# A change to a kernel

A Trainium2 kernel in raw Bass. Each change is traced through the code before it is run; then its result is given, and at the end why.

## The inputs

From the reference program:

~~~python
kernel_name = 'mk_gps_d2_gnn_r8_07d691'
~~~

The reference program's inputs, by name, type and shape:

~~~text
x: float32 [2000, 256]
src: int32 [64000]
dst: int32 [64000]
edge_attr_128: float32 [64000, 128]
edge_attr_16: float32 [64000, 16]
edge_attr_4: float32 [64000, 4]
edge_weight: float32 [64000]
L0_gnn_w1: float32 [256, 64]
L0_gnn_b1: float32 [64]
L0_gnn_kw1: float32 [128, 32]
L0_gnn_kb1: float32 [32]
L0_gnn_kw2: float32 [32, 4160]
L0_gnn_kb2: float32 [4160]
L0_gnn_w2: float32 [64, 256]
L0_gnn_b2: float32 [256]
L0_gnn_g_in: float32 [256]
L0_gnn_be_in: float32 [256]
L0_gnn_m_in: float32 [256]
L0_gnn_v_in: float32 [256]
L0_gnn_g_msg: float32 [64]
L0_gnn_be_msg: float32 [64]
L0_gnn_m_msg: float32 [64]
L0_gnn_v_msg: float32 [64]
L0_gnn_g_upd: float32 [64]
L0_gnn_be_upd: float32 [64]
L0_gnn_m_upd: float32 [64]
L0_gnn_v_upd: float32 [64]
L0_gnn_g_out: float32 [256]
L0_gnn_be_out: float32 [256]
L0_gnn_m_out: float32 [256]
L0_gnn_v_out: float32 [256]
L0_mix_w_qkv: float32 [256, 768]
L0_mix_b_qkv: float32 [768]
L0_mix_kln_g: float32 [32]
L0_mix_kln_b: float32 [32]
L0_mix_vln_g: float32 [32]
L0_mix_vln_b: float32 [32]
L0_mix_w1: float32 [256, 256]
L0_mix_b1: float32 [256]
L0_mix_w2: float32 [256, 256]
L0_mix_b2: float32 [256]
L0_ffn_weight: float32 [256, 256]
L0_ffn_bias: float32 [256]
L1_gnn_W_up0: float32 [64, 64]
L1_gnn_W_up1: float32 [64, 64]
L1_gnn_M1: float32 [16, 64]
L1_gnn_M2: float32 [64, 64]
L1_gnn_M3: float32 [64, 64]
L1_gnn_M4: float32 [64, 256]
L1_gnn_W_lin0: float32 [64, 64]
L1_gnn_W_lin1: float32 [64, 64]
L1_gnn_Wsc0: float32 [64, 64]
L1_gnn_Wsc1: float32 [64, 64]
L1_gnn_Wc0: float32 [64, 5]
L1_gnn_Wc1: float32 [64, 4]
L1_gnn_WB0: float32 [64, 64]
L1_gnn_WB1: float32 [64, 64]
L1_gnn_gamma0: float32 [64]
L1_gnn_beta0: float32 [64]
L1_gnn_gamma1: float32 [64]
L1_mix_Wqkv: float32 [1536, 256]
L1_mix_Wout: float32 [256, 512]
L1_mix_bout: float32 [256]
L1_ffn_attention_mask: float32 [8, 1, 1, 512]
L1_ffn_wr: float32 [256, 1]
L1_ffn_br: float32 [1]
L1_ffn_w1: float32 [256, 1024]
L1_ffn_b1: float32 [1024]
L1_ffn_w2: float32 [1024, 256]
L1_ffn_b2: float32 [256]
~~~

## The kernel

This version passes the check below. Parts that the changes do not touch are left out, as marked.

~~~python
from contextlib import ExitStack
import concourse.bass as bass
from concourse import mybir
F32 = mybir.dt.float32
I32 = mybir.dt.int32
F32R = mybir.dt.float32r
BF16 = mybir.dt.bfloat16
ALU = mybir.AluOpType
ACT = mybir.ActivationFunctionType
AX = mybir.AxisListType
P = 128
N, D, E = 2000, 256, 64000
NT = (N + P - 1) // P
NPAD = NT * P
# ... lines 15 to 18 left out
H = 64
# ... lines 20 to 25 left out
CH = H + 1 + KH
# ... lines 27 to 38 left out
RBS = ROUNDS + 1
OCT = 8 * P
NSLOT = 3
TQ = 6
# ... lines 43 to 50 stand in the diff
SEL = N // 2 - 1
class Area:
    def __init__(self, tensor, start, end):
        self.tensor, self.at, self.end = tensor, start, end
    def take(self, n):
        a = self.at
        self.at += n
        assert self.at <= self.end, (self.at, self.end)
        return self.tensor[:, a:a + n]
def build(nc, A, out):
    ctx = ExitStack()
    with ctx:
        def sb(name, cols, dt=F32, parts=P):
            return ctx.enter_context(nc.sbuf_tensor(name, [parts, cols], dt))
        def sem(name):
            return ctx.enter_context(nc.semaphore(name))
        arena = sb("arena", ARENA)
        ring = sb("ring", RING)
        XT = sb("XT", 2 * NPAD)[:, :].rearrange("p (k n) -> p k n", k=2)
# ... lines 70 to 81 left out
        ps = ctx.enter_context(nc.psum_tensor("ps", [P, 8, 512], F32))
        sm = Area(small, 0, SMALL)
        ident = sm.take(P)
        iota8 = sm.take(WIN)
        st = sm.take(NT * 6).rearrange("p (t s) -> p t s", s=6)
        mv = sm.take(NT * 2).rearrange("p (t s) -> p t s", s=2)
        var = sm.take(NT)
        std = sm.take(NT)
        rs = sm.take(NT)
# ... lines 91 to 94 left out
        ones = sm.take(P)
# ... lines 96 to 105 left out
        boc = sm.take(2)
        bvec = sm.take(2)
        l1v = sm.take(6).rearrange("p (v c) -> p v c", v=3)
        mvo = sm.take(4).rearrange("p (k s) -> p k s", k=2)
        sto = sm.take(2 * 4 * 6).rearrange("p (k c s) -> p k c s", k=2, c=4)
        ss = sm.take(2)
        nrm = sm.take(2)
        osc = sm.take(2)
        obi = sm.take(2)
        brc = sm.take(1)
        fb1 = sm.take(8)
        wcol = sm.take(NT)
        cnt3 = sm.take(3 * NT).rearrange("p (c t) -> p c t", c=3)
        mw = sm.take(NT)
# ... lines 120 to 125 stand in the diff
            return arena[:, off:off + k * NPAD].rearrange("p (k n) -> p k n", k=k)
        YT = cols(0)
        ROW = rows(4096)
        YROW = rows(8192)
        LT = cols(12288)
        H1T = LT
        MO = cols(4096)
        MT = arena[0:H, 16384:16384 + NPAD]
        EA = arena[:, 8192:9728].rearrange("p (g e) -> p g e", g=3)
        KC = arena[:, 9728:11264].rearrange("p (b g c) -> p b g c", b=3, c=32)
# ... lines 136 to 152 left out
        AFT = r0.take(2 * 160).rearrange("p (b e) -> p b e", b=2)
# ... lines 154 to 185 left out
        acc1 = arena[:, 4096:4096 + NA * NPAD].rearrange("p (h n) -> p h n", h=NA)
        a3 = Area(arena, 4096 + NA * NPAD, 23552)
        G1 = a3.take(NSLOT * 4 * D).rearrange("p (g s c) -> p g s c", g=NSLOT, s=4)
        Q = a3.take(2 * 4 * 8 * H).rearrange("p (g s c) -> p g s c", g=2, s=4)
        EV = a3.take(2 * 9 * H).rearrange("p (g b c) -> p g b c", g=2, c=H)
        SS = a3.take(3 * 8 * 32).rearrange("p (o s k w) -> p o s k w", o=3, s=8, k=4)
        OH = a3.take(8 * WIN).rearrange("p (s w) -> p s w", s=8)
        a3b = Area(arena, 26752, 29824)
        R1 = a3b.take(OCT // 2)
        R2 = a3b.take(OCT // 2)
        R3 = a3b.take(OCT // 2)
# ... lines 197 to 214 stand in the diff
        fb2 = r4.take(256)
        fw1 = ring[:, 0:2048].rearrange("p (k c) -> p k c", k=2)
        fw2 = r4.take(2048).rearrange("p (m c) -> p m c", m=8)
        OUTR = XT.rearrange("p k n -> p (k n)").rearrange("p (t d) -> p t d", d=D)
        junk = XT[:, 0, 0:N]
        mtab = nc.dram_tensor("mtab", [NPAD, H], F32, kind="Internal").ap()
        utab = nc.dram_tensor("utab", [NPAD, D], F32, kind="Internal").ap()
        lod = nc.dram_tensor("lod", [ET], F32, kind="Internal").ap()
        S = {n: sem(n) for n in (
            "s_zero", "s_idx", "s_const", "s_x", "s_w0", "s_lod", "s_lo", "s_npass", "s_dve", "s_span",
            "s_bnvar", "s_bnstd", "s_bn", "s_lt", "s_msg", "s_mt", "s_mtr", "s_mrow", "s_mtab",
            "s_wc", "s_kv", "s_kvc", "s_mx", "s_vstd", "s_kvt", "s_kvm", "s_A", "s_Am",
            "s_G", "s_Gm", "s_bv", "s_bvm", "s_h1", "s_h1e", "s_mm", "s_moe", "s_mo",
            "s_e", "s_relu", "s_tr", "s_rc", "s_mask", "s_seg", "s_oc", "s_aff", "s_ae", "s_con", "s_conc",
            "s_rmw", "s_step", "s_base",
            "s_u", "s_ue", "s_o0", "s_w1", "s_ff", "s_up", "s_upr", "s_utab", "s_w4", "s_fw1",
# ... lines 231 to 239 stand in the diff
        rbl = [sem(f"rbl{k}") for k in range(3)]
        g1l = [sem(f"g1l{k}") for k in range(NSLOT)]
        block = ctx.enter_context(nc.Block())
        NLOAD = {}
        def fills(n, of, slots):
            return len(range(n % slots, of, slots))
        turned = ps[:, 5, 0:32 * NA]
        pick = ident.rearrange("p (t k w) -> p k t w", t=4, k=4)
        def sums(t):
            return turned.rearrange("p (h w) -> p h w", h=NA)[:, :, WIN * t:WIN * t + WIN]
# ... lines 250 to 255 left out
        def _(sp):
# ... lines 257 to 286 left out
            sp.dma_start(LO[:, :], lod.rearrange("(a n) -> a n", a=1).broadcast_to([P, ET])).then_inc(S["s_lo"], 16)
# ... lines 288 to 290 left out
            sp.wait_ge(colT[0], 8)
# ... lines 292 to 298 left out
            sp.wait_ge(S["s_ue"], 4)
            for d_, n_ in ((wkv1.rearrange("p k c -> p (k c)"), "wkv1"), (wq1.rearrange("p k c -> p (k c)"), "wq1"),
                           (woT.rearrange("p k c -> p (k c)"), "woT"), (bu.rearrange("p k c -> p (k c)"), "bu"),
# ... lines 302 to 309 stand in the diff
            sp.dma_start(shv.rearrange("p t k -> p (t k)"), A["sh"]).then_inc(S["s_utab"], 16)
            sp.wait_ge(S["s_upr"], 8)
            sp.dma_start(utab.rearrange("(t p) h -> p t h", p=P), UPR).then_inc(S["s_utab"], 16)
# ... lines 313 to 333 left out
        def _(pool):
# ... lines 335 to 345 left out
            with pool.Fori(0, npass) as j:
                for n in range(NQ):
                    pool.wait_ge(S["s_prod"], j * NQ + n + 1)
                    pool.sem_inc(S["s_step"], 1)
                    for k in range(4):
# ... lines 351 to 354 left out
                        else:
                            pool.dma_start(G1[0:1, n % NSLOT, k, 0:H], mtab[0:1, :]).then_inc(g1l[n % NSLOT], 16)
        @block.scalar
        def _(act):
            def rows_and_std(v):
                if v:
                    for i in range(NT // 2):
                        act.wait_ge(rowT[v], i + 1)
                        act.activation(ROW[:, 2 * i:2 * i + 2, :].rearrange("p t d -> p (t d)"),
                                       ps[:, 4 + i % 4, :], ACT.Copy).then_inc(row[v], 1)
                act.wait_ge(lnvar[v], 1)
                act.activation(std, var, ACT.Sqrt).then_inc(lnstd[v], 1)
            def cols_out(v):
                for i in range(NT // 2):
                    c, k = divmod(i, 2)
                    act.wait_ge(colT[v], i + 1)
                    act.activation(YT[:, k, 512 * c:512 * c + 512], ps[:, i % 4, :], ACT.Copy).then_inc(col[v], 1)
            act.wait_ge(S["s_bnvar"], 1)
            act.activation(bns, bnt, ACT.Sqrt).then_inc(S["s_bnstd"], 1)
            rows_and_std(0)
            cols_out(0)
            act.wait_ge(col[0], 8)
            act.wait_ge(S["s_bn"], 1)
            for k in range(2):
                act.activation(LT[:, k, :], YT[:, k, :], ACT.Relu, bias=bnb[:, k:k + 1],
                               scale=bns[:, k:k + 1]).then_inc(S["s_lt"], 1)
            for c in range(4):
                act.wait_ge(S["s_msg"], c + 1)
                act.activation(MT[:, 512 * c:512 * c + 512], ps[0:H, c, :], ACT.Relu, bias=bnb[0:H, 2:3],
                               scale=bns[0:H, 2:3]).then_inc(S["s_mt"], 1)
# ... lines 385 to 389 left out
            act.wait_ge(S["s_w0"], 16 * NLOAD["s_w0"])
            npass = vload(act)
            def relu(j, n):
                act.wait_ge(S["s_e"], j * QT + n + 2)
                act.wait_ge(S["s_tr"], j * QT + max(n - 2, -1) + 2)
                act.activation(RT[:, n % 2, :], ps[:, 0, 0:P], ACT.Relu, bias=kb1c[:, 0:1]).then_inc(S["s_relu"], 1)
            def edges(j, n):
                act.wait_ge(S["s_tr"], j * QT + n + 2)
                act.wait_ge(S["s_seg"], j * QT + max(n - 4, -1) + 2)
                act.activation(MR[:, n % 4, :, H + 1:], ps[:, 1, 0:P].rearrange("p (t q) -> p t q", t=4),
                               ACT.Copy).then_inc(S["s_rc"], 1)
            def affine(j, n):
                act.wait_ge(S["s_aff"], j * XT_ + n + 2)
                ins = None
                if n < QT:
                    ins = act.activation(AF[:, n % 2, :], ps[:, 4, 0:CH], ACT.Copy)
                if n >= 2:
# ... lines 407 to 409 left out
                    ins = act.activation(AFT[0:CH, b % 2, 32 * k:32 * k + 32].rearrange("p (t w) -> p t w", t=4),
# ... lines 411 to 424 left out
            def mix(j, n):
# ... lines 426 to 437 left out
                if n in H1AT:
# ... lines 439 to 443 left out
                    act.activation(H1T[:, o, 512 * c:512 * c + 512], ps[:, 6 + i % 2, :], ACT.Gelu,
                                   bias=bvec[:, o:o + 1]).then_inc(S["s_h1e"], 1)
                if n in MOAT:
# ... lines 447 to 449 left out
                    act.activation(MO[:, o, 512 * c:512 * c + 512], ps[:, 6 + i % 2, :], ACT.Identity,
                                   bias=b2c[:, o:o + 1]).then_inc(S["s_moe"], 1)
# ... lines 452 to 464 left out
            for c in range(4):
                act.wait_ge(S["s_u"], c + 1)
                act.activation(U[half_of(c), NCH * c:NCH * (c + 1)], ps[half_of(c), c, 0:NCH], ACT.Relu,
                               bias=bnb[half_of(c), 3:4], scale=bns[half_of(c), 3:4]).then_inc(S["s_ue"], 1)
# ... lines 469 to 472 left out
            for i in range(NT // 2):
                act.wait_ge(S["s_up"], i + 1)
                act.activation(UPR[:, 2 * i:2 * i + 2, :].rearrange("p t d -> p (t d)"), ps[:, 4 + i % 4, :],
                               ACT.Copy).then_inc(S["s_upr"], 1)
# ... lines 477 to 480 left out
            def collect(j, n, par):
# ... lines 482 to 486 left out
                act.activation(EV[:, par, 5:8:2, :], sg[:, 4:5, :].broadcast_to([P, 2, H]), ACT.Copy).then_inc(S["s_ev"], 1)
# ... lines 488 to 492 left out
            def mix1(j, n):
# ... lines 494 to 503 left out
                if t < NT and f == 4:
                    act.wait_ge(S["s_vnf"], c + 1)
                    act.activation(VS1[:, 0, :], VS1[:, 0, :], ACT.Sqrt).then_inc(S["s_v1std"], 1)
                if t < NT and f == 5:
                    act.wait_ge(S["s_rk1"], c + 1)
                    act.wait_ge(S["s_kvt1"], c + 1)
                    for h in range(8):
                        v = act.activation(VN1[:, 64 * h:64 * h + 64], ps[:, 6, 64 * h:64 * h + 64], ACT.Identity,
                                           scale=VS1[:, 0, h:h + 1])
# ... lines 513 to 519 left out
                if n == HEAD + 4:
                    act.wait_ge(S["s_G1"], j + 1)
                    act.activation(GM1.rearrange("p g c -> p (g c)"), ps[:, 6, :], ACT.Copy).then_inc(S["s_Gm1"], 1)
            act.memzero(acc1[:, 3:NA, :]).then_inc(S["s_acc1"], 1)
            act.sem_inc(S["s_ev"], 2)
            act.sem_inc(S["s_v1n"], 1)
            with act.Fori(0, npass) as j:
# ... lines 527 to 529 left out
                for o in range(NO):
                    silu(j, o + 1, 1)
                    collect(j, 2 * o, 0)
                    mix1(j, 2 * o)
                    silu(j, o + 1, 2)
# ... lines 535 to 569 stand in the diff
                pe.wait_ge(xtd[v], 1)
                for i in range(NT // 2):
                    if v == 3:
                        pe.wait_ge(xtd[v], i // 2 + 1)
                    if i >= 4:
                        pe.wait_ge(row[v], i - 3)
                    for t in range(2):
                        for k in range(2):
                            tr = pe.transpose(ps[:, 4 + i % 4, t * D + k * P:t * D + (k + 1) * P],
                                              XT[:, k, (2 * i + t) * P:(2 * i + t + 1) * P], ident)
                    tr.then_inc(rowT[v], 1)
            def to_cols(v):
                for i in range(NT // 2):
                    c, k = divmod(i, 2)
                    pe.wait_ge(lny[v], 4 * c + 4)
                    if i >= 4:
                        pe.wait_ge(col[v], i - 3)
                    for t in range(4):
                        tr = pe.transpose(ps[:, i % 4, t * P:(t + 1) * P], YROW[:, 4 * c + t, k * P:(k + 1) * P], ident)
                    tr.then_inc(colT[v], 1)
            pe.wait_ge(S["s_const"], 16 * NLOAD["s_const"])
            pe.wait_ge(S["s_idx"], 32)
            pe.wait_ge(S["s_span"], 1)
            pe.transpose(ps[0:1, 7, 0:125], span[0:125, 0:1], ident[0:125, 0:125]).then_inc(S["s_span"], 1)
# ... lines 594 to 600 left out
            for i in range(2):
                pe.wait_ge(S["s_mt"], 2 * i + 2)
                for t in range(8):
                    n = 8 * i + t
                    tr = pe.transpose(ps[:, 4 + i, t * H:(t + 1) * H], MT[:, n * P:(n + 1) * P], ident[0:H, 0:H])
                tr.then_inc(S["s_mtr"], 1)
            pe.wait_ge(S["s_w0"], 16 * NLOAD["s_w0"])
# ... lines 608 to 621 left out
            def edge_rows(j, n):
# ... lines 623 to 625 left out
                pe.transpose(ps[:, 1, 0:P], RT[:, n % 2, :], ident).then_inc(S["s_tr"], 1)
            def affine(j, n, part):
                if part == 0:
                    pe.wait_ge(S["s_ae"], j * XT_ + n + 1)
                    if n >= 2:
                        tr = pe.transpose(ps[0:CH, 4, P:2 * P], AF[:, n % 2, :], ident)
                        if n >= QT:
                            tr.then_inc(S["s_aff"], 1)
# ... lines 634 to 779 left out
            def layer(j, o, layer_, par=0, rbn=0, after=True):
# ... lines 781 to 788 left out
                for h in range(2):
                    for g in range(2):
                        hs = slice(h * H, h * H + k)
# ... lines 792 to 794 left out
            def weights(j, n, quad, octet):
# ... lines 796 to 798 left out
                for a in range(2):
                    c = (2 * quad + a) * P
                    for h in range(2):
                        hs = slice(h * H, (h + 1) * H)
# ... lines 803 to 812 left out
            def turn(j, n, par):
                pe.wait_ge(S["s_ev"], j * NQ + n + 3)
                pe.wait_ge(S["s_rmw1"], j * 4 * (NQ + 2) + 4 * (n + 2) + 1)
                for m, (b, k) in enumerate(((7, 3), (5, 2), (4, 1), (0, 0), (2, 0))):
                    tr = pe.matmul(turned[:, 32 * m:32 * m + 32], EV[:, par, b:b + 2, :].rearrange("p b c -> p (b c)"),
                                   pick[:, k, :, :], start=True, stop=True)
                tr.then_inc(S["s_turn"], 1)
            def mix1(j, n):
# ... lines 821 to 831 left out
                if 1 <= t <= NT and f == 1:
                    pe.wait_ge(S["s_v1n"], c + 1)
                    r = P if t < NT else LAST
                    for g in range(4):
                        mm = pe.matmul(ps[:, 7, g * P:(g + 1) * P], VN1[0:r, g * P:(g + 1) * P],
                                       K1[(t - 1) % 2][0:r, g * P:(g + 1) * P], start=(t == 1 and g == 0), stop=(t == NT),
                                       skip_group_check=True)
# ... lines 839 to 863 left out
            with pe.Fori(0, npass) as j:
# ... lines 865 to 881 left out
                turn(j, NQ - 1, 1)
                pe.wait_ge(S["s_silu"], (j + 1) * MLPS)
                for k in range(3):
# ... lines 885 to 946 stand in the diff
                if t >= 4:
                    pe.wait_ge(S["s_out"], t - 3)
                for m in range(8):
                    mm = pe.matmul(ps[:, 4 + t % 4, 0:D], HT[:, m, t * P:(t + 1) * P], fw2[:, m, :],
# ... lines 951 to 953 left out
        def _(dve):
            links = [0]
            def link(ins):
                links[0] += 1
                ins.then_inc(S["s_dve"], 1)
                dve.wait_ge(S["s_dve"], links[0])
            def layer_norm(v):
                for t in range(NT):
                    if v:
                        dve.wait_ge(row[v], t // 2 + 1)
                    ins = dve.bn_stats(st[:, t, :], ROW[:, t, :])
                link(ins)
                for t in range(NT):
                    ins = dve.bn_aggr(mv[:, t, :], st[:, t, :])
                link(ins)
                dve.tensor_scalar(var, mv[:, :, 1], EPS, None, ALU.add).then_inc(lnvar[v], 1)
                dve.wait_ge(lnstd[v], 1)
                link(dve.reciprocal(rs, std))
                for t in range(NT):
                    dve.tensor_scalar(YROW[:, t, :], ROW[:, t, :], mv[:, t, 0:1], rs[:, t:t + 1],
                                      ALU.subtract, ALU.mult).then_inc(lny[v], 1)
            dve.memset(ROW[:, NT - 1, :], 0.0).then_inc(S["s_zero"], 1)
            dve.memset(XT[:, :, N:NPAD], 0.0).then_inc(S["s_zero"], 1)
# ... lines 977 to 994 left out
            dve.wait_ge(S["s_const"], 16 * NLOAD["s_const"])
            dve.tensor_scalar(bnt, bnv[:, 3, :], EPS, None, ALU.add).then_inc(S["s_bnvar"], 1)
# ... lines 997 to 1014 left out
            dve.wait_ge(S["s_w0"], 16 * NLOAD["s_w0"])
# ... lines 1016 to 1115 left out
            for i in range(8):
                c, o = divmod(i, 2)
                dve.wait_ge(S["s_mo"], i + 1)
                xc = XT[:, o, NCH * c:NCH * (c + 1)]
# ... lines 1120 to 1124 left out
            for i in range(8):
                c, o = divmod(i, 2)
                dve.wait_ge(S["s_mo"], 8 + i + 1)
                xc = XT[:, o, 512 * c:512 * c + 512]
                ins = dve.scalar_tensor_tensor(xc, ps[:, 4 + i % 4, :], bfc[:, o:o + 1], xc, ALU.add, ALU.add)
# ... lines 1130 to 1133 left out
            dve.wait_ge(S["s_w1"], 16 * NLOAD["s_w1"])
# ... lines 1135 to 1138 left out
            dve.wait_ge(colT[2], 8)
            dve.memset(acc1[:, 0:3, :], 0.0).then_inc(S["s_acc1"], 1)
# ... lines 1141 to 1147 left out
            with dve.Fori(0, npass) as j:
# ... lines 1149 to 1153 left out
                def select(t0, o, slot, step):
# ... lines 1155 to 1159 left out
                    else:
                        dve.wait_ge(S["s_oh"], c + 1)
                        dve.tensor_tensor(SS[:, slot, :, :, :], OH.unsqueeze(2).broadcast_to([P, 8, 4, WIN]),
                                          shv[:, bass.ds(t0, 8), :].unsqueeze(3).broadcast_to([P, 8, 4, WIN]),
                                          ALU.mult).then_inc(S["s_oh"], 1)
# ... lines 1165 to 1182 left out
                def mix1(n):
                    t, f = divmod(n, TQ)
                    c = j * NT + t
                    if t < NT and f == 4:
                        dve.wait_ge(S["s_v1q"], c + 1)
                        vs = VS1.rearrange("p u h -> p (u h)")
                        dve.tensor_scalar(vs, vs, 1.0 / 64, EPS, ALU.mult, ALU.add).then_inc(S["s_v1s"], 1)
                        dve.wait_ge(S["s_v1s"], c + 1)
                        dve.tensor_tensor(VS1[:, 0, :], VS1[:, 0, :], VS1[:, 1, :], ALU.mult).then_inc(S["s_vnf"], 1)
                    if t < NT and f == 5:
                        dve.wait_ge(S["s_v1std"], c + 1)
                        dve.reciprocal(VS1[:, 0, :], VS1[:, 0, :]).then_inc(S["s_rk1"], 1)
                    if n == HEAD:
                        dve.wait_ge(S["s_kvt1"], (j + 1) * NT + 1)
                        dve.tensor_tensor(KVM1, ps[:, 7, :].rearrange("p (g c) -> p g c", g=4),
                                          mask64.unsqueeze(1).broadcast_to([P, 4, P]), ALU.mult).then_inc(S["s_kvm1"], 1)
                    if n - 1 in Y1AT:
# ... lines 1200 to 1202 left out
                        xc = XT[:, o, 512 * c:512 * c + 512]
                        dve.scalar_tensor_tensor(xc, ps[:, 6 + i % 2, :], once, xc, ALU.mult, ALU.add).then_inc(S["s_y1e"], 1)
                for n in range(NQ):
# ... lines 1206 to 1209 left out
                    for part in range(3):
                        ins = products(n % 2, n % NSLOT, part)
                    ins.then_inc(S["s_prod"], 1)
# ... lines 1213 to 1218 left out
                    first = window_starts(4 * n, 4)
                    for t in range(4):
                        add1(n, t, first)
                dve.memset(once, 0.0)
# ... lines 1223 to 1298 stand in the diff
                                ps[:, 4 + i, :].rearrange("p (t c) -> p t c", c=P)[:, :, 0]).then_inc(S["s_wcol"], 1)
            dve.wait_ge(S["s_wcol"], 4)
            link(dve.memset(cnt3[:, 0, 0:1], 0.0))
            for t in range(NT):
                w = wcol[:, t:t + 1]
                if t:
                    link(dve.tensor_scalar(junk[:, 0:t * P], WB[:, 0:t * P], w, 0.0, ALU.is_ge, ALU.add,
                                           accum_out=cnt3[:, 0, t:t + 1]))
                link(dve.tensor_scalar(junk[:, t * P:N], WB[:, t * P:N], w, 0.0, ALU.is_gt, ALU.add,
# ... lines 1308 to 1314 left out
            for t in range(NT):
# ... lines 1316 to 1319 left out
                dve.tensor_tensor(o, o, YROW[:, t, :], ALU.add).then_inc(S["s_out"], 1)
def kernel(**inputs):
# ... lines 1322 to 1324 left out
    I = {k: np.asarray(v) for k, v in inputs.items()}
# ... lines 1326 to 1333 left out
    def blocks(parts):
        a = np.zeros((128, 2, 128), np.float32)
        for n, b in enumerate(parts):
            r = 64 * (n % 2)
            a[r:r + 64, n // 2, r:r + 64] = b
        return a.reshape(128, 256)
    A = {}
# ... lines 1341 to 1359 left out
    pat = np.zeros((2, 128, 2, 128), np.float32)
# ... lines 1361 to 1389 left out
    A["wkv"] = kt(np.concatenate([wq[:, :, 1].reshape(D, D), wq[:, :, 2].reshape(D, D)], 1))
    A["bkvr"] = np.concatenate([bq[:, 1].reshape(-1), bq[:, 2].reshape(-1)])[None]
    A["gkv"] = np.tile(np.concatenate([np.tile(m("kln_g"), 8), np.tile(m("vln_g"), 8)]), (128, 1))
    A["bkv"] = np.tile(np.concatenate([np.tile(m("kln_b"), 8), np.tile(m("vln_b"), 8)]), (128, 1))
# ... lines 1394 to 1396 left out
    A["b1c"] = colv(m("b1"))
    A["b2c"] = colv(m("b2")[perm])
    A["wfT"] = kt(np.ascontiguousarray(I["L0_ffn_weight"].T[perm][:, perm]))
# ... lines 1400 to 1406 stand in the diff
        a[:w.shape[0], :64] = w
        a[64:64 + w.shape[0], :64] = w
        return a
    A["m1"], A["m2"], A["m3"] = two(g1("M1")), two(g1("M2")), two(g1("M3"))
    A["m4"] = np.tile(g1("M4"), (2, 1))
    wl = np.zeros((2, 64, NA, 4, 64), np.float32)
    w0, w1 = g1("W_lin0"), g1("W_lin1")
    for half, h, c in ((0, 0, 3), (0, 1, 2), (1, 2, 1), (1, 3, 1), (0, 4, 2), (1, 4, 3)):
        wl[half, :, h, c] = w1
# ... lines 1416 to 1422 stand in the diff
    A["l1v"] = np.concatenate([colv(gam), colv(bet), colv(is0)], 1)
    Wqkv = I["L1_mix_Wqkv"][:, perm]
    A["wq1"] = kt(Wqkv[0:512])
    A["wkv1"] = kt(np.ascontiguousarray(Wqkv[512:].T))
    A["woT"] = kt(np.ascontiguousarray(I["L1_mix_Wout"][perm].T))
    A["boc"] = colv(I["L1_mix_bout"][perm])
    f = lambda n: I["L1_ffn_" + n]
    A["wr"] = colv(f("wr")[perm, 0])
# ... lines 1431 to 1448 left out
~~~

## The check

Each version is built for the chip and then run in the instruction-level simulator with its race detector on. The run must end, and the outputs must be finite and agree with the reference within bounds. A version can fail by a data race, a semaphore race, a deadlock, NaN or inf, wrong values, a read of memory that it has not written, or a refusal by the build. The simulator fills memory that was never written with NaN and refuses most reads of bytes that still belong to an earlier tile.

## Change 1, to the kernel above

~~~diff
--- before.py
+++ after.py
@@ -43,8 +43,9 @@
 HEAD = TQ * NT + 2
 Y1AT = [HEAD + 6 + 2 * i for i in range(8)]
 NCH = 500
+SLOTS = ((0, 3, 0), (1, 2, 0), (4, 2, 3), (2, 0, 1), (3, 0, 1))
 EPS = 1e-5
-SMALL = 1720
+SMALL = 1736
 NA = 5
 ARENA = 32256
 RING = 7744
@@ -120,6 +121,10 @@
         wr = sm.take(2)
         wmean = sm.take(32)
         once = sm.take(1)
+        vm = sm.take(2)
+        mean0 = sm.take(2)
+        bb = sm.take(2)
+        nb = sm.take(8)
         def rows(off):
             return arena[:, off:off + NT * D].rearrange("p (t d) -> p t d", d=D)
         def cols(off, k=2):
@@ -197,18 +202,17 @@
         RBF = a3b.take(3 * OCT // 2).rearrange("p (g e) -> p g e", g=3)
         r3 = Area(ring, 0, 2432)
         shv = r3.take(ETP * 4).rearrange("p (t k) -> p t k", k=4)
-        AR = arena[:, 18432:22528].rearrange("p (t b c) -> p t b c", b=4, c=64)
-        BR = arena[:, 26752:30848].rearrange("p (t b c) -> p t b c", b=4, c=64)
-        TMP = [arena[:, 22528 + 512 * i:23040 + 512 * i].rearrange("p (t c) -> p t c", c=64) for i in range(4)]
-        BT = cols(12320)
-        OT = cols(18432)
+        T4 = arena[:, 14336:18336].rearrange("p (u c n) -> p u c n", u=2, c=4)
+        PQ = arena[:, 18432:20432].rearrange("p (u v n) -> p u v n", u=2, v=2)
+        BC = arena[:, 20480:24480].rearrange("p (u c n) -> p u c n", u=2, c=4)
+        OT = cols(26752)
         HT = cols(12320, 8)
         WB = arena[:, 28704:28704 + NPAD]
         r4 = Area(ring, 2432, 6720)
         wl = vacc[:, 0:NA * D].rearrange("p (h c) -> p h c", h=NA)
-        bdb = r4.take(256).rearrange("p (k c) -> p k c", k=2)
+        wbq = r4.take(128).rearrange("p (k c) -> p k c", k=2)
         bds = r4.take(256).rearrange("p (k c) -> p k c", k=2)
-        wc = r4.take(9 * 64).rearrange("p (v c) -> p v c", v=9)
+        wc = r4.take(9)
         pat = r4.take(512).rearrange("p (a b c) -> p a b c", a=2, b=2)
         wrb = r4.take(256).rearrange("p (k c) -> p k c", k=2)
         ltm = r4.take(P)
@@ -231,9 +235,10 @@
             "s_k1", "s_k1q", "s_v1", "s_v1q", "s_v1s", "s_v1std", "s_rk1", "s_v1n", "s_kvt1", "s_vnf",
             "s_kvm1", "s_A1", "s_Am1", "s_G1", "s_Gm1",
             "s_y1", "s_y1e", "s_acc1", "s_mlp", "s_silu", "s_tpw", "s_prod", "s_seg1", "s_ev", "s_turn", "s_rmw1", "s_oh",
-            "s_ar", "s_are", "s_b", "s_bt", "s_bte", "s_o", "s_oe", "s_nr", "s_nre", "s_nvar", "s_nstd",
+            "s_z", "s_zz", "s_sq", "s_zf", "s_b", "s_o", "s_oe", "s_st", "s_nr", "s_nre", "s_nvar", "s_nstd", "s_obi", "s_ot", "s_nb",
             "s_wb", "s_wbe", "s_wct", "s_wcol", "s_hh", "s_he", "s_yy", "s_out", "s_store", "s_base1")}
-        lnr = [[sem(f"{w}{n}") for n in range(4)] for w in ("rowT", "row", "lnvar", "lnstd", "lny", "colT", "col", "xt")]
+        lnr = [[sem(f"{w}{n}") if n or w not in ("rowT", "row", "xt") else None for n in range(4)]
+               for w in ("rowT", "row", "lnvar", "lnstd", "lny", "colT", "col", "xt")]
         rowT, row, lnvar, lnstd, lny, colT, col, xtd = lnr
         gath = [sem(f"gath{k}") for k in range(4)]
         eal = [sem(f"eal{k}") for k in range(3)]
@@ -302,8 +307,8 @@
                            (m1, "m1"), (m2, "m2"), (m3, "m3"), (m4, "m4"), (mask64, "mask64")):
                 ld(d_, A[n_], "s_w1")
             sp.wait_ge(S["s_o0"], 8)
-            for d_, n_ in ((wl.rearrange("p k c -> p (k c)"), "wl"), (bdb.rearrange("p k c -> p (k c)"), "bdb"),
-                           (bds.rearrange("p k c -> p (k c)"), "bds"), (wc.rearrange("p k c -> p (k c)"), "wc"),
+            for d_, n_ in ((wl.rearrange("p k c -> p (k c)"), "wl"), (wbq.rearrange("p k c -> p (k c)"), "wbq"),
+                           (bds.rearrange("p k c -> p (k c)"), "bds"), (wc, "wc"),
                            (pat.rearrange("p a b c -> p (a b c)"), "pat"), (ltm, "ltm"), (fb2, "fb2"),
                            (fw2.rearrange("p m c -> p (m c)"), "fw2")):
                 ld(d_, A[n_], "s_w4")
@@ -535,35 +540,75 @@
                     silu(j, o + 2, 0)
                     collect(j, 2 * o + 1, 1)
                     mix1(j, 2 * o + 1)
-            for i in range(NT // 2):
-                act.wait_ge(S["s_ar"], i + 1)
-                act.activation(AR[:, 2 * i:2 * i + 2, :, :].rearrange("p t b c -> p (t b c)"), ps[:, 4 + i % 4, :],
-                               ACT.Copy).then_inc(S["s_are"], 1)
-            def back(i):
-                c, k = divmod(i, 2)
-                act.wait_ge(S["s_bt"], i + 1)
-                act.activation(BT[:, k, 512 * c:512 * c + 512], ps[:, i % 4, :], ACT.Copy).then_inc(S["s_bte"], 1)
-            for i in range(4):
-                back(i)
-            for i in range(4, 8):
-                back(i)
-            for i in range(8):
-                c, k = divmod(i, 2)
-                act.wait_ge(S["s_o"], i + 1)
-                act.activation(OT[:, k, 512 * c:512 * c + 512], ps[:, 4 + i % 4, :], ACT.Copy).then_inc(S["s_oe"], 1)
+            act.activation(std, ones[:, 0:NT], ACT.Sqrt)
+            act.wait_ge(S["s_w4"], 16 * NLOAD["s_w4"])
+            for u in range(2):
+                act.wait_ge(S["s_z"], 2 * u + 1)
+                act.activation(T4[:, u, 2:4, :], ps[:, 4 * u + 2:4 * u + 4, 0:NCH], ACT.Square).then_inc(S["s_sq"], 1)
+                act.wait_ge(S["s_z"], 2 * u + 2)
+                act.activation(T4[:, u, 0:2, :], ps[:, 4 * u:4 * u + 2, 0:NCH], ACT.Square).then_inc(S["s_sq"], 1)
+                for v in range(2):
+                    act.activation(PQ[:, u, v, :], ps[:, 4 * u, 0:NCH], ACT.Identity, bias=wc[:, 5 * v:5 * v + 1],
+                                   scale=wc[:, 5 * v + 1:5 * v + 2]).then_inc(S["s_sq"], 1)
+            for u in range(2):
+                for k in (1, 0):
+                    act.wait_ge(S["s_o"], 2 * u + 2 - k)
+                    act.activation(OT[:, k, 2 * NCH * u:2 * NCH * (u + 1)].rearrange("p (a n) -> p a n", a=2),
+                                   ps[:, 4 * u + 2 * k:4 * u + 2 * k + 2, 0:NCH], ACT.Copy).then_inc(S["s_oe"], 1)
             act.wait_ge(S["s_nvar"], 1)
             act.activation(nrm, nrm, ACT.Sqrt).then_inc(S["s_nstd"], 1)
-            rows_and_std(3)
-            cols_out(3)
+            act.wait_ge(S["s_obi"], 1)
+            for c in range(4):
+                oc = OT[:, 0, 512 * c:512 * c + 512]
+                act.activation(oc, oc, ACT.Identity, bias=obi[:, 0:1], scale=osc[:, 0:1]).then_inc(xtd[3], 1)
+            def rows_out(i):
+                act.wait_ge(rowT[3], i + 1)
+                act.activation(ROW[:, 2 * i:2 * i + 2, :].rearrange("p t d -> p (t d)"), ps[:, (i + 4) % 8, :],
+                               ACT.Copy).then_inc(row[3], 1)
+            def std_of(g):
+                act.wait_ge(lnvar[3], g + 1)
+                act.activation(std[:, 4 * g:4 * g + 4], var[:, 4 * g:4 * g + 4], ACT.Sqrt).then_inc(lnstd[3], 1)
+            def normalised(g):
+                act.wait_ge(S["s_nb"], g + 1)
+                for t in range(4 * g, 4 * g + 4):
+                    act.activation(YROW[:, t, :], ROW[:, t, :], ACT.Identity, bias=nb[:, t:t + 1],
+                                   scale=rs[:, t:t + 1]).then_inc(lny[3], 1)
+            def col_out(c):
+                for k in range(2):
+                    act.wait_ge(colT[3], 2 * c + k + 1)
+                    act.activation(YT[:, k, 512 * c:512 * c + 512], ps[:, 4 + 2 * (c % 2) + k, :],
+                                   ACT.Copy).then_inc(col[3], 1)
+            def hidden(i):
+                c, m = divmod(i, 8)
+                act.wait_ge(S["s_hh"], i + 1)
+                act.activation(HT[:, m, 512 * c:512 * c + 512], ps[:, i % 4, :], ACT.Gelu_apprx_tanh,
+                               bias=fb1[:, m:m + 1]).then_inc(S["s_he"], 1)
+            for i in range(4):
+                rows_out(i)
+            std_of(0)
+            rows_out(4)
+            rows_out(5)
+            normalised(0)
+            rows_out(6)
+            rows_out(7)
+            std_of(1)
+            col_out(0)
+            normalised(1)
+            std_of(2)
+            std_of(3)
+            for i in range(4):
+                hidden(i)
+            col_out(1)
+            for i in range(4, 8):
+                hidden(i)
+            col_out(2)
+            col_out(3)
             for c in range(4):
                 act.wait_ge(S["s_wb"], c + 1)
                 act.activation(WB[:, 512 * c:512 * c + 512], ps[:, 4 + c, :], ACT.Identity,
                                bias=brc[:, 0:1]).then_inc(S["s_wbe"], 1)
-            for i in range(32):
-                c, m = divmod(i, 8)
-                act.wait_ge(S["s_hh"], i + 1)
-                act.activation(HT[:, m, 512 * c:512 * c + 512], ps[:, i % 4, :], ACT.Gelu_apprx_tanh,
-                               bias=fb1[:, m:m + 1]).then_inc(S["s_he"], 1)
+            for i in range(8, 32):
+                hidden(i)
         @block.tensor
         def _(pe):
             def to_rows(v):
@@ -885,62 +930,116 @@
                     pe.wait_ge(rbl[k], (j + 1) * RBS * 32)
             pe.wait_ge(S["s_base1"], 1)
             pe.wait_ge(S["s_w4"], 16 * NLOAD["s_w4"])
-            for i in range(NT // 2):
-                if i >= 4:
-                    pe.wait_ge(S["s_are"], i - 3)
+            for u in range(2):
+                begun = []
+                for n, (h, c0, c1) in enumerate(SLOTS):
+                    if n in (2, 3):
+                        pe.wait_ge(S["s_zz"], 2 * u + n - 1)
+                    for a in range(2):
+                        for r, c in ((0, c0), (1, c1)):
+                            hs = slice(r * H, (r + 1) * H)
+                            mm = pe.matmul(ps[a * H:(a + 1) * H, 4 * u + c, 0:NCH], wl[hs, h, c * H:(c + 1) * H],
+                                           acc1[hs, h, (2 * u + a) * NCH:(2 * u + a + 1) * NCH],
+                                           start=((a, c) not in begun), stop=(n in (2, 4)), skip_group_check=True)
+                            begun.append((a, c))
+                    if n in (0, 1):
+                        mm.then_inc(S["s_zz"], 1)
+                    if n in (2, 4):
+                        mm.then_inc(S["s_z"], 1)
+            for u in range(2):
+                pe.wait_ge(S["s_zf"], u + 1)
+                for k in (1, 0):
+                    for a in range(2):
+                        pe.matmul(ps[:, 4 * u + 2 * k + a, 0:NCH], bds[:, k, :],
+                                  YT[:, k, (2 * u + a) * NCH:(2 * u + a + 1) * NCH], start=True, stop=False,
+                                  skip_group_check=True)
+                for k in (1, 0):
+                    if k == 0:
+                        pe.wait_ge(S["s_b"], u + 1)
+                    for c in (2 * k, 2 * k + 1):
+                        for a in range(2):
+                            mm = pe.matmul(ps[c % 2 * H:(c % 2 + 1) * H, 4 * u + 2 * k + a, 0:NCH],
+                                           wbq[a * H:(a + 1) * H, min(c, 1), :], BC[a * H:(a + 1) * H, u, c, :],
+                                           start=False, stop=True, skip_group_check=True)
+                    mm.then_inc(S["s_o"], 1)
+            def rows_x(i):
                 for t in range(2):
-                    for h in range(NA):
-                        mm = pe.matmul(ps[:, 4 + i % 4, t * D:(t + 1) * D], acc1[:, h, (2 * i + t) * P:(2 * i + t + 1) * P],
-                                       wl[:, h, :], start=(h == 0), stop=(h == NA - 1))
-                mm.then_inc(S["s_ar"], 1)
-            def back(i):
-                c, k = divmod(i, 2)
-                pe.wait_ge(S["s_b"], c // 2 + 1)
-                if i >= 4:
-                    pe.wait_ge(S["s_bte"], i - 3)
-                for t in range(4):
-                    tr = pe.transpose(ps[:, i % 4, t * P:(t + 1) * P],
-                                      BR[:, 4 * c + t, 2 * k:2 * k + 2, :].rearrange("p b c -> p (b c)"), ident)
-                tr.then_inc(S["s_bt"], 1)
-            for i in range(4):
-                back(i)
-            for i in range(4, 8):
-                back(i)
-            for i in range(8):
-                c, k = divmod(i, 2)
-                pe.wait_ge(S["s_bte"], i + 1)
-                pe.wait_ge(S["s_oe"], i - 3) if i >= 4 else pe.wait_ge(S["s_are"], 8)
-                pe.matmul(ps[:, 4 + i % 4, :], bdb[:, k, :], BT[:, k, 512 * c:512 * c + 512], start=True, stop=False)
-                pe.matmul(ps[:, 4 + i % 4, :], bds[:, k, :], YT[:, k, 512 * c:512 * c + 512], start=False,
-                          stop=True).then_inc(S["s_o"], 1)
-            pe.wait_ge(S["s_nr"], 1)
-            for o in range(2):
+                    for k in range(2):
+                        pe.matmul(ps[:, (i + 4) % 8, t * D + k * P:t * D + (k + 1) * P],
+                                  XT[:, k, (2 * i + t) * P:(2 * i + t + 1) * P], ident, start=(t == 0 and k == 0),
+                                  stop=False, skip_group_check=True)
+            def rows_o(i):
+                pe.wait_ge(xtd[3], i // 2 + 1)
+                pe.wait_ge(S["s_ot"], i // 2 + 1)
+                for t in range(2):
+                    for k in range(2):
+                        mm = pe.matmul(ps[:, (i + 4) % 8, t * D + k * P:t * D + (k + 1) * P],
+                                       OT[:, k, (2 * i + t) * P:(2 * i + t + 1) * P], ident, start=False, stop=True,
+                                       skip_group_check=True)
+                mm.then_inc(rowT[3], 1)
+            def col_turn(c):
+                pe.wait_ge(lny[3], 4 * c + 4)
                 for k in range(2):
-                    mm = pe.matmul(ps[:, 0, o:o + 1], pat[:, k, o, :], ss[:, k:k + 1], start=(k == 0), stop=(k == 1))
-            mm.then_inc(S["s_nre"], 1)
-            to_rows(3)
-            to_cols(3)
-            pe.wait_ge(row[3], 8)
-            pe.wait_ge(S["s_fw1"], 16)
-            for c in range(4):
-                pe.wait_ge(col[3], 2 * c + 2)
-                for k in range(2):
-                    mm = pe.matmul(ps[:, 4 + c, :], wrb[:, k, :], YT[:, k, 512 * c:512 * c + 512],
-                                   start=(k == 0), stop=(k == 1))
-                mm.then_inc(S["s_wb"], 1)
-            for i in range(4):
-                pe.wait_ge(S["s_wbe"], 4)
-                for t in range(4):
-                    tr = pe.transpose(ps[:, 4 + i, t * P:(t + 1) * P], WB[:, (4 * i + t) * P:(4 * i + t + 1) * P], ident)
-                tr.then_inc(S["s_wct"], 1)
-            for i in range(32):
+                    if c >= 2:
+                        pe.wait_ge(col[3], 2 * c - 3 + k)
+                    for t in range(4):
+                        tr = pe.transpose(ps[:, 4 + 2 * (c % 2) + k, t * P:(t + 1) * P],
+                                          YROW[:, 4 * c + t, k * P:(k + 1) * P], ident)
+                    tr.then_inc(colT[3], 1)
+            def hidden(i):
                 c, m = divmod(i, 8)
+                if m == 0:
+                    pe.wait_ge(col[3], 2 * c + 2)
                 if i >= 4:
                     pe.wait_ge(S["s_he"], i - 3)
                 for k in range(2):
                     mm = pe.matmul(ps[:, i % 4, :], fw1[:, k, m * P:(m + 1) * P], YT[:, k, 512 * c:512 * c + 512],
                                    start=(k == 0), stop=(k == 1))
                 mm.then_inc(S["s_hh"], 1)
+            pe.wait_ge(S["s_oe"], 2)
+            pe.wait_ge(S["s_st"], 1)
+            rows_x(4)
+            rows_x(5)
+            pe.wait_ge(S["s_nr"], 1)
+            pe.wait_ge(S["s_oe"], 4)
+            for o in range(2):
+                for k in range(2):
+                    mm = pe.matmul(ps[:, 7, o:o + 1], pat[:, k, o, :], ss[:, k:k + 1], start=(k == 0), stop=(k == 1))
+            mm.then_inc(S["s_nre"], 1)
+            rows_x(6)
+            rows_x(7)
+            for i in range(3):
+                rows_x(i)
+            pe.wait_ge(S["s_nvar"], 1)
+            rows_x(3)
+            for i in range(NT // 2):
+                rows_o(i)
+            col_turn(0)
+            pe.wait_ge(S["s_fw1"], 16)
+            pe.wait_ge(row[3], 8)
+            for i in range(4):
+                hidden(i)
+            col_turn(1)
+            for i in range(4, 8):
+                hidden(i)
+            col_turn(2)
+            col_turn(3)
+            for c in range(4):
+                pe.wait_ge(col[3], 2 * c + 2)
+                pe.wait_ge(col[3], 6 if c < 2 else 8)
+                for k in range(2):
+                    mm = pe.matmul(ps[:, 4 + c, :], wrb[:, k, :], YT[:, k, 512 * c:512 * c + 512],
+                                   start=(k == 0), stop=(k == 1))
+                mm.then_inc(S["s_wb"], 1)
+            for i in range(8, 12):
+                hidden(i)
+            for i in range(4):
+                pe.wait_ge(S["s_wbe"], 4)
+                for t in range(4):
+                    tr = pe.transpose(ps[:, 4 + i, t * P:(t + 1) * P], WB[:, (4 * i + t) * P:(4 * i + t + 1) * P], ident)
+                tr.then_inc(S["s_wct"], 1)
+            for i in range(12, 32):
+                hidden(i)
             pe.wait_ge(S["s_wcol"], 4)
             for t in range(NT):
                 pe.wait_ge(S["s_he"], 8 * (t // 4) + 8)
@@ -1223,76 +1322,87 @@
                 next_windows(b0 + j * per + per)
             dve.drain().then_inc(S["s_base1"], 1)
             dve.wait_ge(S["s_w4"], 16 * NLOAD["s_w4"])
-            t0, t1, t2, t3 = TMP
-            def W(v):
-                return wc[:, v, :].unsqueeze(1).broadcast_to([P, NT // 2, 64])
-            def tt(o, a, b, op):
-                link(dve.tensor_tensor(o, a, b, op))
-            for h in range(2):
-                A_ = AR[:, h * NT // 2:(h + 1) * NT // 2, :, :]
-                B_ = BR[:, h * NT // 2:(h + 1) * NT // 2, :, :]
-                A0 = A_[:, :, 0, :]
-                dve.wait_ge(S["s_are"], 4 * h + 4)
-                tt(t0, A_[:, :, 1, :], A_[:, :, 1, :], ALU.mult)
-                tt(t1, A_[:, :, 2, :], A_[:, :, 2, :], ALU.mult)
-                tt(t0, t0, t1, ALU.add)
-                tt(t1, A_[:, :, 3, :], A_[:, :, 3, :], ALU.mult)
-                tt(t0, t0, t1, ALU.add)
-                tt(t1, A0, A0, ALU.mult)
-                tt(t2, A0, W(1), ALU.mult)
-                tt(t2, t2, W(0), ALU.add)
-                tt(t3, t1, W(3), ALU.mult)
-                tt(t2, t2, t3, ALU.add)
-                tt(t3, t0, W(4), ALU.mult)
-                tt(t2, t2, t3, ALU.add)
-                tt(t2, t2, A0, ALU.mult)
-                tt(t3, t0, W(2), ALU.mult)
-                tt(B_[:, :, 0, :], t2, t3, ALU.add)
-                tt(t2, A0, W(6), ALU.mult)
-                tt(t2, t2, W(5), ALU.add)
-                tt(t3, t1, W(7), ALU.mult)
-                tt(t2, t2, t3, ALU.add)
-                tt(t3, t0, W(8), ALU.mult)
-                tt(t2, t2, t3, ALU.add)
-                for x in range(3):
-                    ins = dve.tensor_tensor(B_[:, :, 1 + x, :], A_[:, :, 1 + x, :], t2, ALU.mult)
-                ins.then_inc(S["s_b"], 1)
-            dve.wait_ge(S["s_oe"], 8)
-            for k in range(2):
-                for c in range(4):
-                    ins = dve.bn_stats(sto[:, k, c, :], OT[:, k, c * NCH:(c + 1) * NCH])
-            link(ins)
+            dve.tensor_copy(wrb, wr.unsqueeze(2).broadcast_to([P, 2, P]))
+            dve.tensor_tensor(bb, l1v[:, 1, :], boc, ALU.add)
+            def mark(ins):
+                links[0] += 1
+                ins.then_inc(S["s_dve"], 1)
+                return links[0]
+            for u in range(2):
+                aa, s1, s2, s3 = (T4[:, u, c, :] for c in range(4))
+                p, g = PQ[:, u, 0, :], PQ[:, u, 1, :]
+                dve.wait_ge(S["s_sq"], 4 * u + 1)
+                link(dve.tensor_tensor(s2, s2, s3, ALU.add))
+                dve.wait_ge(S["s_sq"], 4 * u + 2)
+                sum_done = mark(dve.tensor_tensor(s1, s1, s2, ALU.add))
+                dve.wait_ge(S["s_sq"], 4 * u + 3)
+                p_done = mark(dve.scalar_tensor_tensor(p, aa, wc[:, 3:4], p, ALU.mult, ALU.add))
+                dve.wait_ge(S["s_sq"], 4 * u + 4)
+                g_done = mark(dve.scalar_tensor_tensor(g, aa, wc[:, 7:8], g, ALU.mult, ALU.add))
+                dve.wait_ge(S["s_dve"], max(sum_done, p_done))
+                p_done = mark(dve.scalar_tensor_tensor(p, s1, wc[:, 4:5], p, ALU.mult, ALU.add))
+                dve.wait_ge(S["s_dve"], g_done)
+                g_done = mark(dve.scalar_tensor_tensor(g, s1, wc[:, 8:9], g, ALU.mult, ALU.add))
+                dve.wait_ge(S["s_dve"], p_done)
+                p_done = mark(dve.tensor_tensor(p, p, ps[:, 4 * u, 0:NCH], ALU.mult))
+                dve.wait_ge(S["s_dve"], g_done)
+                dve.tensor_tensor(BC[:, u, 1:4, :], ps[:, 4 * u + 1:4 * u + 4, 0:NCH],
+                                  g.unsqueeze(1).broadcast_to([P, 3, NCH]), ALU.mult).then_inc(S["s_zf"], 1)
+                dve.wait_ge(S["s_dve"], p_done)
+                dve.scalar_tensor_tensor(BC[:, u, 0, :], s1, wc[:, 2:3], p, ALU.mult, ALU.add).then_inc(S["s_b"], 1)
+            dve.memset(OT[:, :, N:NPAD], 0.0)
+            for u in range(2):
+                for k in (1, 0):
+                    dve.wait_ge(S["s_o"], 2 * u + 2 - k)
+                    for a in range(2):
+                        ins = dve.bn_stats(sto[:, k, 2 * u + a, :], ps[:, 4 * u + 2 * k + a, 0:NCH])
+                ins.then_inc(S["s_st"], 1)
+            dve.wait_ge(S["s_st"], 2)
             for k in range(2):
                 ins = dve.bn_aggr(mvo[:, k, :], sto[:, k, :, :].rearrange("p c s -> p (c s)"))
             link(ins)
             link(dve.tensor_tensor(ss, mvo[:, :, 0], mvo[:, :, 0], ALU.mult))
             dve.tensor_tensor(ss, ss, mvo[:, :, 1], ALU.add).then_inc(S["s_nr"], 1)
+            link(dve.tensor_tensor(vm, mvo[:, :, 1], l1v[:, 2, :], ALU.mult))
+            dve.tensor_tensor(mean0, mvo[:, :, 0], l1v[:, 2, :], ALU.mult)
+            link(dve.tensor_scalar(vm, vm, EPS, None, ALU.add))
             dve.wait_ge(S["s_nre"], 1)
-            link(dve.tensor_copy(nrm, ps[:, 0, 0:2]))
-            link(dve.tensor_copy(nrm[0:H, 0:1], mvo[0:H, 0, 1:2]))
-            dve.tensor_scalar(nrm, nrm, EPS, None, ALU.add).then_inc(S["s_nvar"], 1)
+            dve.tensor_tensor(nrm, ps[:, 7, 0:2], vm, ALU.add).then_inc(S["s_nvar"], 1)
             dve.wait_ge(S["s_nstd"], 1)
             link(dve.reciprocal(osc, nrm))
             link(dve.tensor_tensor(osc, osc, l1v[:, 0, :], ALU.mult))
-            link(dve.tensor_tensor(obi, mvo[:, :, 0], osc, ALU.mult))
-            link(dve.tensor_tensor(obi, obi, l1v[:, 2, :], ALU.mult))
-            link(dve.tensor_tensor(obi, l1v[:, 1, :], obi, ALU.subtract))
-            link(dve.tensor_tensor(obi, obi, boc, ALU.add))
-            dve.tensor_copy(wrb, wr.unsqueeze(2).broadcast_to([P, 2, P]))
+            link(dve.tensor_tensor(obi, mean0, osc, ALU.mult))
+            dve.tensor_tensor(obi, bb, obi, ALU.subtract).then_inc(S["s_obi"], 1)
+            dve.wait_ge(S["s_obi"], 1)
+            dve.wait_ge(S["s_oe"], 4)
             for c in range(4):
-                for k in range(2):
-                    xc = XT[:, k, 512 * c:512 * c + 512]
-                    ins = dve.scalar_tensor_tensor(xc, OT[:, k, 512 * c:512 * c + 512], osc[:, k:k + 1], xc, ALU.mult,
-                                                   ALU.add)
-                links[0] += 1
-                ins.then_inc(S["s_dve"], 1)
-            for c in range(4):
-                dve.wait_ge(S["s_dve"], links[0] - 3 + c)
-                for k in range(2):
-                    xc = XT[:, k, 512 * c:512 * c + 512]
-                    ins = dve.tensor_scalar(xc, xc, obi[:, k:k + 1], None, ALU.add)
-                ins.then_inc(xtd[3], 1)
-            layer_norm(3)
+                oc = OT[:, 1, 512 * c:512 * c + 512]
+                dve.tensor_scalar(oc, oc, osc[:, 1:2], obi[:, 1:2], ALU.mult, ALU.add).then_inc(S["s_ot"], 1)
+            def scales(g):
+                dve.wait_ge(lnstd[3], g + 1)
+                link(dve.reciprocal(rs[:, 4 * g:4 * g + 4], std[:, 4 * g:4 * g + 4]))
+                if g < 2:
+                    dve.scalar_tensor_tensor(nb[:, 4 * g:4 * g + 4], mv[:, 4 * g:4 * g + 4, 0], -1.0,
+                                             rs[:, 4 * g:4 * g + 4], ALU.mult, ALU.mult).then_inc(S["s_nb"], 1)
+            for g in range(4):
+                for i in range(2 * g, 2 * g + 2):
+                    dve.wait_ge(row[3], i + 1)
+                    for t in range(2 * i, 2 * i + 2):
+                        ins = dve.bn_stats(st[:, t, :], ROW[:, t, :])
+                    if g and i == 2 * g:
+                        scales(g - 1)
+                link(ins)
+                for t in range(4 * g, 4 * g + 4):
+                    ins = dve.bn_aggr(mv[:, t, :], st[:, t, :])
+                link(ins)
+                dve.tensor_scalar(var[:, 4 * g:4 * g + 4], mv[:, 4 * g:4 * g + 4, 1], EPS, None,
+                                  ALU.add).then_inc(lnvar[3], 1)
+            scales(3)
+            for t in range(8, NT):
+                if t == 8:
+                    dve.wait_ge(lny[3], 8)
+                dve.tensor_scalar(YROW[:, t, :], ROW[:, t, :], mv[:, t, 0:1], rs[:, t:t + 1],
+                                  ALU.subtract, ALU.mult).then_inc(lny[3], 1)
             for i in range(4):
                 dve.wait_ge(S["s_wct"], i + 1)
                 dve.tensor_copy(wcol[:, 4 * i:4 * i + 4],
@@ -1400,7 +1510,7 @@
     A["bfc"] = colv(I["L0_ffn_bias"][perm])
     g1 = lambda n: I["L1_gnn_" + n]
     A["bu"] = blocks([g1("W_up0")] + [g1("W_up1")] * 3)
-    A["bdb"] = blocks([g1("WB0")] + [g1("WB1")] * 3)
+    A["wbq"] = np.tile(np.concatenate([g1("WB0"), g1("WB1")], 1), (2, 1))
     A["bds"] = blocks([g1("Wsc0")] + [g1("Wsc1")] * 3)
     def two(w):
         a = np.zeros((128, 128), np.float32)
@@ -1416,7 +1526,7 @@
     for half, h in ((1, 0), (1, 1), (0, 2), (0, 3)):
         wl[half, :, h, 0] = w0
     A["wl"] = wl.reshape(128, NA * D)
-    A["wc"] = np.tile(np.concatenate([g1("Wc0").T.reshape(-1), g1("Wc1").T.reshape(-1)]), (128, 1))
+    A["wc"] = np.tile(np.concatenate([g1("Wc0"), g1("Wc1")], 1), (2, 1))
     gam = np.concatenate([g1("gamma0")] + [g1("gamma1")] * 3)
     bet = np.concatenate([g1("beta0"), np.zeros(192, np.float32)])
     is0 = np.concatenate([np.ones(64, np.float32), np.zeros(192, np.float32)])
~~~

### Trace

1. Hunks in order.
 - SLOTS is added; SMALL goes 1720→1736.
 - `vm`, `mean0`, `bb`, `nb` take 2+2+2+8 = 14 columns.
 - AR, BR, TMP and BT go. T4 is arena 14336:18336, PQ 18432:20432, BC 20480:24480, OT 26752:30848. `wbq` (128) replaces `bdb`; `wc` shrinks to 9.
 - Semaphores: 11 names become 15, and three layer-norm ones (index 0) become None.
 - SP loads `wbq` and `wc`.
 - ACT, PE and DVE tails are rewritten (banks 0-7).
 - Host: `wbq` is (128,128), `wc` (128,9).

2. Space and names. Growth in `sm` is 14 against 16 added. `r4` now takes 128+256+9+512+256+128+256+2048 = 3593 of 4288. Semaphores rise by 4−3 = 1. The None entries are safe for `rows_and_std(0)` and `layer_norm(0)`, since both index `row[v]` only under `if v`. Whether `to_rows(0)` is called is not printed.

3. Does the slot table match the weights? Host: (half 0,h0)→c3, (half 1,h0)→c0, h1→c2/c0, h4→c2/c3, h2 and h3→c0/c1. SLOTS says the same. `begun` gives one start per (a,c), and the two `a` halves write different quadrants, so no start clears another group.

4. Can two row tiles meet in one bank? The Trainium skill's PSUM page makes that a collision. For u=0, slot 0 has rows 0-63→bank 3 and rows 64-127→bank 0; slot 1 has 2 and 0; slot 2 has 2 and 3. Bank 3 changes row tile at slot 2, and `pe.wait_ge(S["s_zz"], 2*u+n-1)` asks for 1, slot 0's increment. Slot 3 sends rows 0-63 to bank 0 and asks for 2. For u=1 the values are 3 and 4. In the second stage, `wbq[a*H:...]` writes bank 4u+2k+a, one row tile per bank. Closed.

5. Polynomial. Old: p=(W0+W1·A0+W3·A0²+W4·s)·A0+W2·s. New: PQ[0] is bias wc0, scale wc1; DVE adds aa·wc3 and s1·wc4, multiplies by ps[4u], then adds s1·wc2. The gate uses 5,6,7,8 likewise. Partition is a*64+channel, and the host tiles twice. `s_sq` per u: squares of banks 2,3; squares of 0,1; p; g, waited at 4u+1..4u+4. `mark` values are waited before each reuse: `max(sum_done, p_done)`, `g_done`, `p_done`. These hold.

6. Do `bds` matmuls overwrite A while it is read? PE waits `s_zf` u+1, put on the BC[1:4] product. The p·ps[4u] product is issued before it on DVE, whose queue is strict FIFO by the skill, and that product's reads precede. ACT's reads were waited through `s_sq` 4u+4. `BC[:,u,0]` is read only in the k==0 part after `s_b`.

7. Regions. acc1 ends at 4096+5·2048=14336, where T4 begins, so squares do not touch it. T4, PQ and BC cover old G1, Q, EV and SS; PE reaches `s_z` only after `s_base1`, a DVE drain, and after the `rbl` waits. The final G1 loads' waits are in left-out lines; the old BT (12320:16416) lay on all three G1 slots too. OT on R/RBF is behind the `rbl` waits. HT's m=7 (26656:28704) overlaps OT k=0, and WB overlaps OT k=1; both are written after PE increments (`s_hh`, `s_wb`) that follow every `rows_o`.

8. ACT's copy and DVE's statistics: do they touch one bank at once? ACT waits `s_o` ≥ 2u+2−k, then copies banks 4u+2k, 4u+2k+1. DVE waits the same value, then runs `bn_stats` on the same banks. No line orders the two. Both only read, so no byte depends on order. The PSUM page, however, says ScalarE-read with VectorE-read in one bank × quadrant raises PSUM_COLLISION on silicon. Whether this check counts two reads as a conflict, the Trainium skill does not say. This remains open.

9. Bank reuse. `rows_x(4)`, (5), (6), (7) use banks 0-3 behind `s_oe` 2 and `s_st` 1. The `pat` matmul in bank 7 waits `s_nr` and `s_oe` 4. `rows_x(0..2)` take 4-6; `rows_x(3)` takes 7 after `s_nvar`, DVE's read. In each bank the first matmul starts; the other three regions find clear bits and overwrite; `rows_o` then adds. `col_turn(0)` on 4,5 follows `lny` 4, which ACT gives after `rows_out(5)`. `hidden(0)` on bank 0 waits row 8. `col_turn(2)` waits col 1 and 2; (3) waits 3 and 4. WB c=0,1 waits col 6; c=2,3 waits 8.

10. Cycle search. DVE g=0 needs row 2, giving lnvar 1; ACT `std_of(0)` gives lnstd 1. DVE `scales(0)` runs after row 3; `normalised(0)` needs nb 1 and rows 5,6 are already issued. `scales(1)` needs lnstd 2, from `std_of(1)` after row 8, and lnvar 2 needs row 4. ACT `col_out(0)` needs `col_turn(0)`, which needs lny 4. `std_of(2)` and (3) follow `normalised(1)`; DVE g=3 asks lnstd 3 only after lnvar 3. PE's `hidden(4..7)` needs he 1..4, from ACT's hidden 0..3 before `col_out(1)`. PE `hidden(8..11)` needs he 5..8, done before WB. Everything advances.

11. `lny[3]` is raised by ACT for t<8 and DVE for t≥8. `dve.wait_ge(lny[3], 8)` at t=8 separates them, so lny 4 and 8 have one meaning.

12. Normalisation. obi = bb − mean0·osc equals the old form. nrm = ps + var·is0 + EPS replaces an overwrite of `nrm[0:H,0]`, so it needs `pat` to send zero to the first 64 channels. `pat` starts from zeros but its filling is left out, so this cannot be settled. OT tails are memset before `s_obi`. ACT's in-place rescale of OT k=0 reads its own copies through the `s_oe`→`s_nre`→`s_nvar` chain; DVE's k=1 waits `s_oe` 4. XT is no longer updated, and the printed final add uses YROW.

13. Weighing. No certain fault was found. The possible ones are the unordered pair of reads in step 8, then `pat` in step 12. The riskiest new write, HT over OT, closes with the `s_hh` wait after `rows_o`. The forecast is that it passes, with a PSUM bank conflict the leading alternative.

Verdict before the run: it passes the check (chance of passing: 66 in 100).

### Result

The version failed with a data race.

~~~text
PsumBankConflict: PSUM bank conflict (core 0): DVE READ(ps) and the earlier Activation READ(ps) both use PSUM bank 2, partitions 0-31, and nothing orders them: the earlier instruction is Activation instruction #1777 and engine DVE is only synchronized with Activation instructions through #1776.
Prior Instruction I-9876 : ACT Activation wait:S[s_o]>=1 out=[dt.float32@arena_set+28800:[[32256, 128], [1, 1000]]] in=[dt.float32@ps_set+1024:[[4096, 128], [512, 2], [1, 500]], 0, 1, 0] func=ActivationFunctionType.Copy  update:S[s_oe]++1
Current Instruction I-36245 : DVE BNStats wait:S[s_o]>=1 out=[dt.float32@small_set+1079:[[1736, 128], [1, 6]]] in=[dt.float32@ps_set+1024:[[4096, 128], [1, 500]]] 
~~~

## Trying a fix

Step 8 named this pair: `s_o` >= 1 releases both ACT's `Copy` from `ps` bank 2 and DVE's `BNStats`, whose clock reaches only Activation #1776, not #1777. DVE must wait for `s_oe` instead; that one loop covers all eight banks.

~~~diff
--- before.py
+++ after.py
@@ -1354,5 +1354,5 @@
             for u in range(2):
                 for k in (1, 0):
-                    dve.wait_ge(S["s_o"], 2 * u + 2 - k)
+                    dve.wait_ge(S["s_oe"], 2 * u + 2 - k)
                     for a in range(2):
                         ins = dve.bn_stats(sto[:, k, 2 * u + a, :], ps[:, 4 * u + 2 * k + a, 0:NCH])
~~~

ACT raises `s_oe` once per pair of banks in the order DVE visits them, so the same count means that ACT's read has ended; PE's writes are ordered through ACT's `s_o` wait. ACT waits for no DVE statistics before its four copies, so no cycle forms, and no count or space changes. Later bank uses keep their `s_oe` and `s_st` waits. The unprinted `pat` filling and faults later in the rewritten tail remain the risk. Chance of passing: 77 in 100.

The patched version passed the check.

The run confirms that ordering the two readers cures the race, and the later bank uses passed with it; the patched version was not run on a chip. It gives up DVE's statistics on a pair of banks beside ACT's copy of that pair. "DVE must wait for `s_oe`" is too strong: ACT could wait for the statistics instead. PE's `s_oe` 2 wait is now implied by `s_st` 1.

## Why change 1 failed

The deciding rule is the Trainium skill's PSUM page: two engines that access one bank × 32-partition quadrant at the same time collide, reads against reads included. Before the change `dve.wait_ge(S["s_oe"], 8)` held the statistics behind every copy, and `bn_stats` took them from `OT` in SBUF. A chip would be harmed if the reads overlap: the page reports an error status and mostly wrong data for colliding readers.

The trace in hindsight. Step 8 found the exact pair, waits and banks, and gave the page's rule. It also argued "Both only read, so no byte depends on order" and left the matter open, and step 13 forecast a pass. That argument carries the rule for ordinary memory into PSUM. The same page says colliding readers mostly get wrong data, so bytes do depend on timing. The check runs with its "race detector on" and fails a version for "a data race". With no line ordering the two, the trace had enough to forecast a failure.

Step 4's "one row tile per bank" is incomplete: the 128-row `bds[:, k, :]` matmul starts each of those banks before the 64-row `wbq` one adds to it. That was not the fault reported.

The doubt in step 12 over `pat` does not matter to the result: the patched version passed with its filling and its use unchanged.

To carry over. When a change lets two different engines among TensorE, ScalarE and VectorE access one PSUM bank × quadrant, look for waits that order the two accesses, whichever columns they touch; that both only read does not close the question.
